# A change to a kernel

A Trainium2 kernel in raw Bass for eight cores. Each change is traced through the code before it is run; then its result is given, and at the end why.

## The inputs

The reference program's inputs, by name, type and shape, before any split over the cores:

~~~text
x: float32 [4, 512, 512]
ctx_1024: float32 [4, 512, 256]
g_xattn: float32 [2]
g_ffn: float32 [2]
L0_xattn_Wq: float32 [128, 256]
L0_xattn_bq: float32 [128]
L0_xattn_Wk: float32 [128, 256]
L0_xattn_bk: float32 [128]
L0_ffn_w_gate_up: float32 [4096, 512]
L0_ffn_w_down: float32 [512, 2048]
L1_xattn_Wq: float32 [512, 2048]
L1_xattn_Wk: float32 [256, 2048]
L1_xattn_Wv: float32 [256, 2048]
L1_xattn_Wo: float32 [2048, 512]
L1_xattn_gq: float32 [128]
L1_xattn_gk: float32 [128]
L1_ffn_gate_w: float32 [512, 8]
L1_ffn_w1: float32 [8, 512, 256]
L1_ffn_b1: float32 [8, 256]
L1_ffn_w2: float32 [8, 256, 512]
L1_ffn_b2: float32 [8, 512]
L1_ffn_shared_w1: float32 [512, 512]
L1_ffn_shared_b1: float32 [512]
L1_ffn_shared_w2: float32 [512, 512]
L1_ffn_shared_b2: float32 [512]
~~~

## The kernel

This version passes the check below. Parts that the changes do not touch are left out, as marked.

~~~python
from contextlib import ExitStack
import numpy as np
from concourse import mybir
F32 = mybir.dt.float32
F32R = mybir.dt.float32r
ALU = mybir.AluOpType
ACT = mybir.ActivationFunctionType
AX_X = mybir.AxisListType.X
CORES = 8
P = 128
B, S, D = 4, 512, 512
N = B * S // CORES
HALVES = S // N
T = N // P
SC = S // P
DC = D // P
CC = 256 // P
# ... lines 18 to 21 left out
H, HD = 16, 128
PAIRS = H // 2
QUADS = H // 4
E = 8
EXPERT_GROUPS = E + 2
EPS = 1e-5
TILE = 1024
COL_BQ, COL_BK, COL_GQ, COL_GK, COL_B1 = 4, 5, 6, 7, 8
NCOL = COL_B1 + EXPERT_GROUPS * IC
RAW_SLOTS, RING = 3, 4
WARM_UP, KEEP_WARM = 7, (6, 5)
# ... lines 33 to 42 stand in the diff
for _g in range(SWIGLU_GROUPS + 1):
    for _block in ([("g", _g), ("u", _g)] if _g < SWIGLU_GROUPS else []) + ([("d", _g - 1)] if _g else []):
        SWIGLU_ORDER += [_block] + SWIGLU_FILL.get(_block, [])
EVAC_ORDER = []
for _x in SWIGLU_ORDER:
    EVAC_ORDER.append(_x)
    if _x[0] in "gud" or (_x[0] == "K" and _x[2] == 3):
        EVAC_ORDER.append(("split", _x[:2]))
for _n in range(len(EVAC_ORDER) - 1, -1, -1):
    if EVAC_ORDER[_n][0] == "split":
        _m = _n + 1
# ... lines 54 to 65 stand in the diff
OUT_LAST = [(12, 1), (13, 1), (15, 0), (14, 1), (15, 1)]
OUT_ORDER = [x for h in range(1, H) for x in OUT_FIRST[h]] + OUT_LAST
QUERY_LEAD = 3
FIRST_RELEASES = {h: [("Wq", h // 2 + 1)] for h in range(1, 12, 2)}
SECOND_RELEASES = {h: [("Wo", h // 2 - 1)] for h in range(3, 10, 2)}
FIRST_RELEASES[14] = [("Wo", 4), ("Wq", 7)]
SECOND_RELEASES[15] = [("Wo", 5)]
ATTENTION_TILES = [("Wq", 1)] + [x for p in range(2, PAIRS) for x in (("Wq", p), ("Wo", p - 2))] + [
    ("Wo", PAIRS - 2), ("Wo", PAIRS - 1)]
EXPERT_TILES = [("w1", 0)] + [x for g in range(1, EXPERT_GROUPS) for x in (("w1", g), ("w2", g - 1))] + [
# ... lines 76 to 82 stand in the diff
    return LO_ON_VECTOR[:i + 1].count(LO_ON_VECTOR[i])
def wo_count(h, t):
    return OUT_ORDER.index((h, t)) + 1
def kv_at(task):
    return KV_TASKS.index(task)
def kv_done(n):
    return KV_BANK[:n + 1].count(KV_BANK[n])
def kv_count(kind, task):
    return [x[0] for x in KV_TASKS[:kv_at(task) + 1]].count(kind)
def three(nc, out, a_hi, a_lo, b_hi, b_lo, first, last):
    nc.tensor.matmul(out, a_hi, b_hi, start=first, stop=False)
    nc.tensor.matmul(out, a_hi, b_lo, start=False, stop=False)
    return nc.tensor.matmul(out, a_lo, b_hi, start=False, stop=last)
# ... lines 96 to 99 left out
def build(nc, x_in, ctx_in, wa_in, wkv_in, wb_in, wc_in, wd_in, cols_in, gate_in, b2_in, out):
    ctx = ExitStack()
    with ctx:
        def sb(name, shape, dt=F32):
            return ctx.enter_context(nc.sbuf_tensor(name, shape, dt))
        def sem(name):
            return ctx.enter_context(nc.semaphore(name))
        X = sb("X", [P, T, D])
        XN = sb("XN", [P, T, D])
        P32 = XN
        RAW = sb("RAW", [P, RAW_SLOTS, TILE])
        SQ = sb("SQ", [P, 512])
        IDENT = sb("IDENT", [P, P])
        COLS = sb("COLS", [P, NCOL])
# ... lines 114 to 116 left out
        TG = sb("TG", [P, 4])
        GQK = sb("GQK", [P, 1])
        ONE = sb("ONE", [P, 2])
        WARM = sb("WARM", [P, 2])
# ... lines 121 to 126 left out
        SUMS = sb("SUMS", [P, SC])
        RSUM = sb("RSUM", [P, SC])
        NB = sb("NB", [P, T])
        SSK = sb("SSK", [P, SC, 4])
        RK = sb("RK", [P, SC, 4])
        VQ = sb("VQ", [P, 2 * T])
        SQ_Q = sb("SQ_Q", [P, 2 * HD])
        RQ = sb("RQ", [P, 2, 2, T])
        XTh = sb("XTh", [P, DC, N], F32R)
        XTl = sb("XTl", [P, DC, N], F32R)
# ... lines 137 to 140 left out
        KT = sb("KT", [P, H * 2 * S], F32R)
        V012 = sb("V012", [P, 3, 2, SC, 512], F32R)
        with nc.sbuf_tensor("WORK", [P, 4096], F32) as WORK:
            pass
        V3 = sb("V3", [P, 2, SC, 512], F32R)
        PS = ctx.enter_context(nc.psum_tensor("PS", [P, 8, 512], F32))
        CTh, CTl = (CP[:, k, :].rearrange("p (c n) -> p c n", c=CC) for k in range(2))
        PTh, PTl = (CP[:, k, :].rearrange("p (c n) -> p c n", c=SC) for k in range(2))
        K32 = WORK[:, 2048:4096].rearrange("p (t n) -> p t n", t=SC)
        def keys(h):
            return KT[:, 2 * S * h:2 * S * h + S], KT[:, 2 * S * h + S:2 * S * (h + 1)]
        def values(q):
            v = V012[:, q] if q < 3 else V3
            return v[:, 0], v[:, 1]
        warm = sem("warm")
        setup, cols_ld, x_ld, tanh_done, gqk_done = (sem(n) for n in ("setup", "cols_ld", "x_ld", "tanh_done", "gqk_done"))
        raw_ld = [sem(f"raw_ld{k}") for k in range(RAW_SLOTS)]
        w_hi, w_lo = sem("w_hi"), [sem("w_lo_pool"), sem("w_lo_vector")]
        ctx_ld = [sem(f"ctx_ld{c}") for c in range(CC)]
        ctx_hi, ctx_lo, wa_hi, wa_lo = (sem(n) for n in ("ctx_hi", "ctx_lo", "wa_hi", "wa_lo"))
# ... lines 161 to 168 stand in the diff
        g_mm, u_mm, silu, h32, h_hi, h_lo, d_mm, b_acc = (
            sem("b_" + n) for n in ("g_mm", "u_mm", "silu", "h32", "h_hi", "h_lo", "d_mm", "acc"))
        q_mm, q_cp, q_sq, qt_mm, q_hi, q_lo, vq, rq, s_mm, c_max, c_nb, c_exp, c_rsum, c_nrm, c_t_mm, c_t_hi, c_t_lo = (
            sem("c_" + n) for n in ("q_mm", "q_cp", "q_sq", "qt_mm", "q_hi", "q_lo", "vq", "rq", "s_mm", "max", "nb", "exp", "rsum", "nrm",
                                    "t_mm", "t_hi", "t_lo"))
        pv_mm, o_hi, o_lo, wo_mm, c_acc = (sem("c_" + n) for n in ("pv_mm", "o_hi", "o_lo", "wo_mm", "acc"))
        gate_ld, gate_hi, gate_lo, b2_hi, b2_lo, tri = (sem("d_" + n) for n in ("gate_ld", "gate_hi", "gate_lo", "b2_hi", "b2_lo", "tri"))
        lgt_mm, lgt, lg_mm, lg, gate_exp, gate_step, gates, gt_mm, gt_hi, gt_lo = (
            sem("d_" + n) for n in ("lgt_mm", "lgt", "lg_mm", "lg", "gate_exp", "gate_step", "gates", "gt_mm", "gt_hi", "gt_lo"))
        e1_mm, e32, e_hi, e_lo, e2_mm, d_acc, stored = (
            sem("d_" + n) for n in ("e1_mm", "e32", "e_hi", "e_lo", "e2_mm", "acc", "stored"))
        def tile_source(tile):
            kind, k = tile
            if kind in ("K", "V"):
# ... lines 183 to 185 left out
            if kind in ("Wq", "Wo"):
                return wc_in[k, ("Wq", "Wo").index(kind)]
            return wd_in[k, ("w1", "w2").index(kind)]
        def tile_done(tile):
            kind, k = tile
            return {"K": (kv_mm, 0), "V": (kv_mm, 0), "g": (g_mm, k + 1), "u": (u_mm, k + 1), "d": (d_mm, T * (k + 1)),
                    "Wq": (q_mm, 2 * k + 2), "Wo": (wo_mm, max(wo_count(2 * k + j, t) for j in range(2) for t in range(T)) if kind == "Wo" else 0), "w1": (e1_mm, IC * (k + 1)),
# ... lines 193 to 199 stand in the diff
        def wait_tile(pe, tile):
            i = TILE_AT[tile]
            pe.wait_ge(w_lo[LO_ON_VECTOR[i]], lo_count(i))
        def tile_hi(act, i):
            slot, loads = raw_of(i)
            act.wait_ge(raw_ld[slot], 16 * loads)
            if i >= RING:
                act.wait_ge(*tile_done(TILES[i - RING]))
            nc.scalar.activation(W_hi[:, i % RING, :], RAW[:, slot, :], ACT.Copy).then_inc(w_hi, 1)
        def tile_lo(eng, ops, i):
            eng.wait_ge(w_hi, i + 1)
            ops.tensor_tensor(W_lo[:, i % RING, :], RAW[:, raw_of(i)[0], :], f32(W_hi[:, i % RING, :]),
                              ALU.subtract).then_inc(w_lo[LO_ON_VECTOR[i]], 1)
        def lo_after(eng, ops, tile):
            i = TILE_AT[tile] + RING
            if i < len(TILES) and LO_ON_VECTOR[i] == (ops is nc.vector):
                tile_lo(eng, ops, i)
        def tile_after(act, tile):
# ... lines 218 to 224 stand in the diff
            nc.vector.bn_aggr(MV[:, t, :], ST[:, t, :]).then_inc(ln_mv, 1)
        def ln_rsqrt(pool, k):
            for t in range(T):
                pool.wait_ge(ln_mv, T * k + t + 1)
                nc.gpsimd.tensor_scalar(VE[:, t:t + 1], MV[:, t, 1:2], EPS, None, ALU.add).then_inc(ln_ve, 1)
                pool.wait_ge(ln_ve, T * k + t + 1)
                nc.gpsimd.tensor_tensor(RSTD[:, t:t + 1], VE[:, t:t + 1], NHALF[:, 0:1], ALU.pow).then_inc(ln_rstd, 1)
        def ln_scale(dve, k, t):
            dve.wait_ge(ln_rstd, T * k + t + 1)
            nc.vector.tensor_scalar(XN[:, t, :], X[:, t, :], MV[:, t, 0:1], RSTD[:, t:t + 1], ALU.subtract,
                                    ALU.mult).then_inc(ln_xn, 1)
        def ln_transpose(pe, k, t):
            pe.wait_ge(ln_xn, T * k + t + 1)
            for c in range(DC):
                last = nc.tensor.transpose(PS[:, LN_BANKS[k][t], c * P:(c + 1) * P], XN[:, t, c * P:(c + 1) * P], IDENT[:, :])
            last.then_inc(ln_tr, 1)
        def ln_tile(k, t):
            rows = slice(t * P, (t + 1) * P)
            return PS[:, LN_BANKS[k][t], :].rearrange("p (c n) -> p c n", c=DC), XTh[:, :, rows], XTl[:, :, rows]
        def ln_hi_part(act, k, t):
            bank, hi, _ = ln_tile(k, t)
            act.wait_ge(ln_tr, T * k + t + 1)
            nc.scalar.activation(hi, bank, ACT.Copy).then_inc(ln_hi, 1)
        def ln_lo_part(dve, k, t):
            bank, hi, lo = ln_tile(k, t)
            dve.wait_ge(ln_hi, T * k + t + 1)
            nc.vector.tensor_tensor(lo, bank, f32(hi), ALU.subtract).then_inc(ln_lo, 1)
        def kv_tensor(pe, task):
# ... lines 253 to 260 stand in the diff
                for c in range(SC):
                    pe.wait_ge(k_norm, SC * q + c + 1)
                    last = nc.tensor.transpose(PS[:, bank, c * P:(c + 1) * P], K32[:, c, t * HD:(t + 1) * HD], IDENT[:, :])
            else:
                wait_tile(pe, (kind, q))
                wh, wl = parts((kind, q))
                for c in range(CC):
                    rows = slice(t * P, (t + 1) * P)
                    last = three(nc, PS[:, bank, :], CTh[:, c, rows], CTl[:, c, rows], wh[:, c * 512:(c + 1) * 512],
                                 wl[:, c * 512:(c + 1) * 512], c == 0, c == CC - 1)
            last.then_inc(kv_mm, 1)
        def kv_scalar(act, task):
            kind, q, t = task
            n = kv_at(task)
# ... lines 275 to 281 stand in the diff
                nc.scalar.activation(values(q)[0][:, t, :], bank, ACT.Copy).then_inc(v_hi, 1)
        def kv_vector(dve, task):
            kind, q, t = task
# ... lines 285 to 300 stand in the diff
                nc.vector.scalar_tensor_tensor(kl, bank, GQK[:, 0:1], f32(kh), ALU.mult, ALU.subtract).then_inc(
                    kv_free[KV_BANK[n]], 1)
            else:
                vh, vl = values(q)
                dve.wait_ge(v_hi, kv_count("V", task))
# ... lines 306 to 312 stand in the diff
            pool.wait_ge(k_rms, n)
            k = K32[:, t, :].rearrange("p (h d) -> p h d", h=4)
            nc.gpsimd.tensor_tensor(k, k, RK[:, t, :].unsqueeze(2).to_broadcast([P, 4, HD]), ALU.mult).then_inc(k_norm, 1)
        AP32 = WORK[:, 0:2048].rearrange("p (t n) -> p t n", t=SC)
        APTh = KT[:, 8192:10240].rearrange("p (c m) -> p c m", c=SC)
        APTl = KT[:, 10240:12288].rearrange("p (c m) -> p c m", c=SC)
        QKh = KT[:, 12288:13312].rearrange("p (j n) -> p j n", j=2)
        QKl = KT[:, 13312:14336].rearrange("p (j n) -> p j n", j=2)
        WAh = KT[:, 14336:14848].rearrange("p (c n) -> p c n", c=CC)
        WAl = KT[:, 14848:15360].rearrange("p (c n) -> p c n", c=CC)
# ... lines 323 to 325 left out
        def head_parts(h):
            at = 2 * S * h
# ... lines 328 to 336 left out
        BIAS = [COLS[:, COL_BQ:COL_BQ + 1], COLS[:, COL_BK:COL_BK + 1]]
        A_QK_BANK = [2, 3]
        GATE_BANK, UP_BANK = [6, 4], [7, 5]
        Q_BANK, O_BANK, S_BANK, T_BANK = 2, 3, 4, 6
        LG_BANK, GT_BANK, E1_BANK, E2_BANK = 0, 1, [2, 3], [4, 6]
        Q32 = SQ
        LOG = SQ[:, 0:16].rearrange("p (t e) -> p t e", t=T)
        RANK = SQ[:, 16:32].rearrange("p (t e) -> p t e", t=T)
        GATES = SQ[:, 32:50].rearrange("p (t e) -> p t e", t=T)
        GS = SQ[:, 50:66].rearrange("p (t e) -> p t e", t=T)
        LGT = XN[0:E, 1, 0:N]
        LMAX, GSUM = SQ[:, 66:68], SQ[:, 68:70]
        CMP, CEQ = (SQ[:, 192 + 128 * k:320 + 128 * k].rearrange("p (t e j) -> p t e j", t=T, e=E) for k in range(2))
# ... lines 350 to 362 stand in the diff
                    if i >= RAW_SLOTS:
                        sp.wait_ge(w_lo[LO_ON_VECTOR[i - RAW_SLOTS]], lo_count(i - RAW_SLOTS))
                    sp.dma_start(RAW[:, raw_of(i)[0], :], tile_source(tile)).then_inc(raw_ld[raw_of(i)[0]], 16)
                    if tile == ("Wq", 0):
                        sp.dma_start(GATE_RAW[:, :, :], gate_in).then_inc(gate_ld, 16)
                        sp.dma_start(B2_RAW[:, :], b2_in).then_inc(gate_ld, 16)
                for n, (t, part) in enumerate(LAST_PARTS):
                    sp.wait_ge(d_acc, T * (EXPERT_GROUPS - 1) + n + 1)
                    sp.dma_start(out[t * P:(t + 1) * P, part], X[:, t, part]).then_inc(stored, 16)
                sp.wait_ge(stored, 16 * len(LAST_PARTS))
            @block.gpsimd
            def _(pool):
# ... lines 375 to 378 left out
                nc.gpsimd.memset(ONE[:, :], 1.0).then_inc(setup, 1)
# ... lines 380 to 385 left out
                def tile_after(tile):
                    lo_after(pool, nc.gpsimd, tile)
                def query_rms(p):
                    pool.wait_ge(q_sq, T * (p + 1))
                    nc.gpsimd.tensor_scalar(VQ[:, :], VQ[:, :], HD * EPS, None, ALU.add).then_inc(vq, 1)
                    pool.wait_ge(vq, p + 1)
                    if p >= 2:
# ... lines 393 to 408 stand in the diff
                    elif kind == "split":
                        if which[0] == ("d", SWIGLU_GROUPS - 2):
                            ln_rsqrt(pool, 2)
                        tile_after(which[0])
                tile_after(("V", 2))
                query_rms(0)
                tile_after(("Wq", 0))
                tile_after(("V", 3))
                for h in range(H):
                    if h % 2 and h + 1 < H:
                        query_rms((h + 1) // 2)
                    for tile in FIRST_RELEASES.get(h, []) + SECOND_RELEASES.get(h, []):
                        tile_after(tile)
                ln_rsqrt(pool, 3)
                tile_after(("Wo", PAIRS - 2))
                tile_after(("Wo", PAIRS - 1))
                for tile in EXPERT_TILES:
# ... lines 426 to 468 stand in the diff
                        act.wait_ge(d_mm, T * g)
                    nc.scalar.activation(QH[:, 0, :], H32, ACT.Copy).then_inc(h_hi, 1)
                for block_ in EVAC_ORDER:
                    kind, g = block_[:2]
                    if kind == "split":
                        tile_after(act, g)
                    elif kind == "g":
# ... lines 476 to 478 left out
                        nc.scalar.activation(SIL, PS[:, GATE_BANK[g % 2], :], ACT.Silu).then_inc(silu, 1)
# ... lines 480 to 487 left out
                def copy_queries(p, t):
# ... lines 489 to 492 left out
                    nc.scalar.activation(Q32[:, pair], PS[:, Q_BANK, pair], ACT.Copy).then_inc(q_cp, 1)
                def split_queries(p):
# ... lines 495 to 497 left out
                    nc.scalar.activation(QH[:, 0, :], PS[:, Q_BANK, :], ACT.Copy).then_inc(q_hi, 1)
                def exps(h, t):
# ... lines 500 to 502 left out
                    nc.scalar.activation(P32[:, t, :], PS[:, S_BANK + t, :], ACT.Exp, bias=NB[:, t:t + 1],
                                         scale=RQ[:, h // 2 % 2, h % 2, t:t + 1],
                                         accum_out=SUMS[:, t:t + 1]).then_inc(c_exp, 1)
                def head_hi(h):
                    act.wait_ge(pv_mm, h + 1)
                    nc.scalar.activation(head_parts(h)[0], PS[:, O_BANK, 0:N], ACT.Copy).then_inc(o_hi, 1)
# ... lines 509 to 513 left out
                tile_after(act, ("V", 2))
# ... lines 515 to 521 left out
                tile_after(act, ("Wq", 0))
# ... lines 523 to 526 left out
                tile_after(act, ("V", 3))
# ... lines 528 to 558 left out
                nc.scalar.activation(WARM[:, 0:1], ONE[:, 0:1], ACT.Gelu).then_inc(warm, 1)
                tile_after(act, ("Wo", PAIRS - 2))
                def expert_hi(g):
# ... lines 562 to 564 left out
                    nc.scalar.activation(EH[g % 2][0].rearrange("p i n -> p (i n)"), E32[g % 2], ACT.Copy).then_inc(e_hi, 1)
# ... lines 566 to 569 left out
                nc.scalar.activation(LGT, PS[0:E, GT_BANK, 0:N], ACT.Copy).then_inc(lgt, 1)
                for g in range(EXPERT_GROUPS):
                    if g >= 2:
                        act.wait_ge(e_lo, g - 1)
                    for i in range(IC):
# ... lines 575 to 578 left out
                        nc.scalar.activation(E32[g % 2][:, i * N:(i + 1) * N], PS[:, E1_BANK[g % 2], i * N:(i + 1) * N], ACT.Gelu,
                                             bias=COLS[:, b1:b1 + 1]).then_inc(e32, 1)
# ... lines 581 to 585 left out
                    if g == 3:
                        act.wait_ge(gt_mm, 1)
                        nc.scalar.activation(GTh, PS[0:E + 1, GT_BANK, 0:N], ACT.Copy).then_inc(gt_hi, 1)
                    if g:
                        tile_after(act, ("w2", g - 1))
            @block.vector
            def _(dve):
                dve.wait_ge(raw_ld[1], 16)
                nc.vector.tensor_copy(WAh.rearrange("p c n -> p (c n)"), RAW[:, 1, 0:512]).then_inc(wa_hi, 1)
                dve.wait_ge(wa_hi, 1)
                nc.vector.tensor_tensor(WAl.rearrange("p c n -> p (c n)"), RAW[:, 1, 0:512],
                                        f32(WAh.rearrange("p c n -> p (c n)")), ALU.subtract).then_inc(wa_lo, 1)
                for c in range(CC):
# ... lines 599 to 608 stand in the diff
                for j in range(2):
# ... lines 610 to 658 stand in the diff
                late_keys = [("KT", QUADS - 1, j) for j in (2, 3)]
                for block_ in EVAC_ORDER:
                    kind, g = block_[:2]
                    if block_ in late_keys:
                        continue
                    if kind == "split":
                        lo_after(dve, nc.vector, g)
                    elif kind == "u":
# ... lines 667 to 670 left out
                        nc.vector.tensor_tensor(H32, SIL, PS[:, UP_BANK[g % 2], :], ALU.mult).then_inc(h32, 1)
# ... lines 672 to 691 left out
                def query_sums(p, t):
# ... lines 693 to 698 left out
                    for j in range(2):
                        q = Q32[:, (2 * t + j) * HD:(2 * t + j + 1) * HD]
                        last = nc.vector.scalar_tensor_tensor(SQ_Q[:, j * HD:(j + 1) * HD], q, 1.0, q, ALU.mult, ALU.mult,
                                                              accum_out=VQ[:, j * T + t:j * T + t + 1])
# ... lines 703 to 793 left out
                def gate_weights():
                    dve.wait_ge(gate_exp, 1)
                    rows = [P, T, E]
# ... lines 797 to 807 left out
                def add_expert(g):
                    for n, (t, part) in enumerate(expert_parts(g)):
# ... lines 810 to 812 left out
                        gate = TG[:, 3:4] if g in (0, EXPERT_GROUPS - 1) else GS[:, t, g - 1:g]
                        nc.vector.scalar_tensor_tensor(X[:, t, part], PS[:, expert_bank(g, n), part], gate, X[:, t, part],
                                                       ALU.mult, ALU.add).then_inc(d_acc, 1)
# ... lines 816 to 830 left out
            def _(pe):
                def keep_warm(products, bank):
                    for _ in range(products):
                        nc.tensor.matmul(PS[:, bank, 0:P], IDENT[:, :], IDENT[:, :], start=True, stop=True)
                pe.wait_ge(setup, 4)
                keep_warm(WARM_UP, 0)
                for c in range(CC):
                    for sem_, value, w, rows in ((ctx_hi, c + 1, WAh, CTh), (wa_lo, 1, WAl, CTh), (ctx_lo, c + 1, WAh, CTl)):
                        pe.wait_ge(sem_, value)
                        if c == 0:
                            pe.wait_ge(wa_hi, 1)
                        for j in range(2):
                            last = nc.tensor.matmul(PS[:, A_QK_BANK[j], :], w[:, c, j * P:(j + 1) * P], rows[:, c, :],
# ... lines 844 to 882 stand in the diff
                    kind, g = block_[:2]
                    if kind in ("K", "KT"):
                        kv_tensor(pe, block_)
                        continue
                    wait_tile(pe, block_)
                    wh, wl = parts(block_)
                    if kind == "d":
                        pe.wait_ge(h_lo, g + 1)
                        for t in range(T):
                            rows = slice(t * P, (t + 1) * P)
                            for i in range(IC):
                                last = three(nc, PS[:, t, :], Hh[:, i, rows], Hl[:, i, rows], wh[:, i * D:(i + 1) * D],
                                             wl[:, i * D:(i + 1) * D], g == 0 and i == 0, g == SWIGLU_GROUPS - 1 and i == IC - 1)
                            last.then_inc(d_mm, 1)
# ... lines 897 to 899 left out
                    bank = (GATE_BANK if kind == "g" else UP_BANK)[g % 2]
                    for i in range(IC):
                        for c in range(DC):
                            w = slice(c * GCOLS + i * P, c * GCOLS + (i + 1) * P)
                            last = three(nc, PS[:, bank, i * N:(i + 1) * N], wh[:, w], wl[:, w], XTh[:, c, :], XTl[:, c, :],
                                         c == 0, c == DC - 1)
                    last.then_inc(g_mm if kind == "g" else u_mm, 1)
                def queries(p, t):
# ... lines 908 to 911 left out
                    wait_tile(pe, ("Wq", p))
                    wh, wl = parts(("Wq", p))
                    rows = slice(t * P, (t + 1) * P)
                    for c in range(DC):
                        w = slice(c * 2 * HD, (c + 1) * 2 * HD)
                        last = three(nc, PS[:, Q_BANK, t * 2 * HD:(t + 1) * 2 * HD], XTh[:, c, rows], XTl[:, c, rows], wh[:, w],
                                     wl[:, w], c == 0, c == DC - 1)
                    last.then_inc(q_mm, 1)
                def queries_t(p):
                    pe.wait_ge(q_cp, T * (p + 1))
                    for j in range(2):
                        for t in range(T):
                            last = nc.tensor.transpose(PS[:, Q_BANK, j * N + t * P:j * N + (t + 1) * P],
                                                       Q32[:, (2 * t + j) * HD:(2 * t + j + 1) * HD], IDENT[:, :])
                    last.then_inc(qt_mm, 1)
                def scores(h):
                    kh, kl = keys(h)
                    pe.wait_ge(q_lo, h // 2 + 1)
                    for t in range(T):
                        if h:
                            pe.wait_ge(c_exp, T * (h - 1) + t + 1)
                        rows = slice(t * P, (t + 1) * P)
                        three(nc, PS[:, S_BANK + t, :], Qh[:, h % 2, rows], Ql[:, h % 2, rows], kh, kl, True, True).then_inc(s_mm, 1)
                def probs_t(h):
                    for j in range(2):
                        if h:
                            pe.wait_ge(c_t_lo, 2 * (h - 1) + j + 1)
                        for c in range(2):
                            for t in range(T):
                                if j == 0:
                                    pe.wait_ge(c_nrm, T * h + t + 1)
                                last = nc.tensor.transpose(PS[:, T_BANK + j, c * N + t * P:c * N + (t + 1) * P],
                                                           P32[:, t, (2 * j + c) * P:(2 * j + c + 1) * P], IDENT[:, :])
                        last.then_inc(c_t_mm, 1)
                def heads_out(h):
# ... lines 947 to 952 left out
                    for c in range(SC):
                        pe.wait_ge(c_t_lo, 2 * h + c // 2 + 1)
                        last = three(nc, PS[:, O_BANK, 0:N], vh[:, c, d], vl[:, c, d], PTh[:, c, :], PTl[:, c, :], c == 0,
                                     c == SC - 1)
                    last.then_inc(pv_mm, 1)
                def out_product(h, t):
# ... lines 959 to 962 left out
                    rows = slice(t * P, (t + 1) * P)
# ... lines 964 to 996 left out
                def expert_in(g):
# ... lines 998 to 1001 left out
                    for i in range(IC):
                        for c in range(DC):
                            w = slice(c * GCOLS + i * P, c * GCOLS + (i + 1) * P)
                            last = three(nc, PS[:, E1_BANK[g % 2], i * N:(i + 1) * N], wh[:, w], wl[:, w], XTh[:, c, :],
                                         XTl[:, c, :], c == 0, c == DC - 1)
                        last.then_inc(e1_mm, 1)
                def expert_out(g):
# ... lines 1009 to 1013 left out
                    for n, (t, part) in enumerate(expert_parts(g)):
                        rows = slice(t * P, (t + 1) * P)
# ... lines 1016 to 1019 left out
                        for i in range(IC):
                            w = slice(i * D + part.start, i * D + part.stop)
                            last = three(nc, PS[:, expert_bank(g, n), part], hh[:, i, rows], hl[:, i, rows], wh[:, w], wl[:, w],
                                         i == 0, i == IC - 1 and not last_g)
                        if last_g:
                            last = three(nc, PS[:, expert_bank(g, n), part], GTh[:, rows], GTl[:, rows], B2h[:, part],
# ... lines 1026 to 1094 left out
~~~

## The check

Each version is built for the chip and then run in the instruction-level simulator with its race detector on. The run must end, and the outputs must be finite and agree with the reference within bounds. A version can fail by a data race, a semaphore race, a deadlock, NaN or inf, wrong values, a read of memory that it has not written, or a refusal by the build. The simulator fills memory that was never written with NaN and refuses most reads of bytes that still belong to an earlier tile.

## Change 1, to the kernel above

~~~diff
--- before.py
+++ after.py
@@ -33,10 +33,10 @@
 SWIGLU_FILL = {
     ("u", 1): [("KT", 0, 0), ("KT", 0, 1)], ("d", 0): [("KT", 0, 2), ("KT", 0, 3)],
     ("g", 2): [("K", 1, 0), ("K", 1, 1)], ("u", 2): [("K", 1, 2), ("K", 1, 3)],
-    ("u", 3): [("KT", 1, 0), ("KT", 1, 1)], ("d", 2): [("KT", 1, 2), ("KT", 1, 3)],
-    ("g", 4): [("K", 2, 0), ("K", 2, 1)], ("u", 4): [("K", 2, 2), ("K", 2, 3)],
-    ("u", 5): [("KT", 2, 0), ("KT", 2, 1)], ("d", 4): [("KT", 2, 2), ("KT", 2, 3)],
-    ("g", 6): [("K", 3, 0), ("K", 3, 1)], ("u", 6): [("K", 3, 2), ("K", 3, 3)],
+    ("d", 2): [("KT", 1, 0), ("KT", 1, 1)], ("g", 4): [("KT", 1, 2), ("KT", 1, 3), ("K", 2, 0)],
+    ("u", 4): [("K", 2, 1), ("K", 2, 2)], ("d", 3): [("K", 2, 3)],
+    ("d", 4): [("KT", 2, 0), ("KT", 2, 1)], ("g", 6): [("KT", 2, 2), ("KT", 2, 3), ("K", 3, 0)],
+    ("u", 6): [("K", 3, 1), ("K", 3, 2)], ("d", 5): [("K", 3, 3)],
     ("d", 6): [("KT", 3, j) for j in range(4)],
 }
 SWIGLU_ORDER = []
@@ -54,12 +54,12 @@
         while _m < len(EVAC_ORDER) and EVAC_ORDER[_m][0] == "KT":
             _m += 1
         EVAC_ORDER.insert(_m - 1, EVAC_ORDER.pop(_n))
-HEAD_FILL = [[("V", 0, 0)], [("V", 0, 1), ("V", 0, 2)], [("V", 0, 3)], [("K", 0, t) for t in range(4)],
-             [("V", 1, t) for t in range(4)]]
+HEAD_FILL = [("V", 0, t) for t in range(4)] + [("V", 1, t) for t in range(4)] + [("K", 0, t) for t in range(4)]
+HEAD_BANKS = [0, 1, 2, 3, 0, 1, 4, 5, 0, 1, 0, 1]
 GAP_FILL = [("V", 2, t) for t in range(4)] + [("V", 3, t) for t in range(4)]
-KV_TASKS = [x for x in sum(HEAD_FILL, []) + SWIGLU_ORDER + GAP_FILL if x[0] in ("K", "KT", "V")]
+KV_TASKS = [x for x in HEAD_FILL + SWIGLU_ORDER + GAP_FILL if x[0] in ("K", "KT", "V")]
 GAP_BANKS = [2, 3, 6, 7] + [2, 3, 6, 7, 3, 6, 7, 3]
-KV_BANK = [0] + [2 + n % 2 for n in range(1, len(KV_TASKS) - len(GAP_BANKS))] + GAP_BANKS
+KV_BANK = HEAD_BANKS + [2 + n % 2 for n in range(len(KV_TASKS) - len(HEAD_BANKS) - len(GAP_BANKS))] + GAP_BANKS
 OUT_FIRST = {h: [(h - 1, t) for t in range(T)] for h in range(1, H)}
 for _h, _late in ((9, []), (10, []), (11, []), (12, []), (13, [(8, 1), (9, 1)]), (14, [(10, 1)]), (15, [(11, 1)])):
     OUT_FIRST[_h] = [(_h - 1, 0)] + _late
@@ -76,7 +76,7 @@
     ("w2", EXPERT_GROUPS - 1)]
 LAST_PARTS = [(t, slice(0, D)) for t in range(T - 1)] + [(T - 1, slice(n * D // 2, (n + 1) * D // 2)) for n in range(2)]
 SWIGLU_TILES = [(x[0], x[1]) for x in SWIGLU_ORDER if x[0] in "gud" or (x[0] in ("K", "V") and x[2] == 3)]
-TILES = [("V", 0), ("K", 0), ("V", 1)] + SWIGLU_TILES + [("V", 2), ("Wq", 0), ("V", 3)] + ATTENTION_TILES + EXPERT_TILES
+TILES = [("V", 0), ("V", 1), ("K", 0)] + SWIGLU_TILES + [("V", 2), ("Wq", 0), ("V", 3)] + ATTENTION_TILES + EXPERT_TILES
 TILE_AT = {tile: i for i, tile in enumerate(TILES)}
 LO_ON_VECTOR = [tile[0] in ("g", "d", "w2") or tile in (("V", 0), ("K", 1), ("K", 2), ("V", 2)) for tile in TILES]
 def lo_count(i):
@@ -161,8 +161,9 @@
         ln_stat, ln_mv, ln_ve, ln_rstd, ln_xn, ln_tr, ln_hi, ln_lo = (
             sem("ln_" + n) for n in ("stat", "mv", "ve", "rstd", "xn", "tr", "hi", "lo"))
         kv_mm = sem("kv_mm")
-        kv_free = {bank: sem(f"kv_free{bank}") for bank in (0, 2, 3, 6, 7)}
-        k_sum, k_eps, k_rms, k_norm, v_hi, kt_hi = (sem(n) for n in ("k_sum", "k_eps", "k_rms", "k_norm", "v_hi", "kt_hi"))
+        kv_free = {bank: sem(f"kv_free{bank}") for bank in range(8)}
+        k_cp, k_sq, k_eps, k_rms, k_norm, v_hi, kt_hi = (
+            sem(n) for n in ("k_cp", "k_sq", "k_eps", "k_rms", "k_norm", "v_hi", "kt_hi"))
         a_qk_mm, a_qk_hi, a_qk_lo, a_e_mm, a_max, a_exp, a_rsum, a_nrm, a_t_mm, a_t_hi, a_t_lo, a_o_mm, a_acc = (
             sem("a_" + n) for n in ("qk_mm", "qk_hi", "qk_lo", "e_mm", "max", "exp", "rsum", "nrm", "t_mm", "t_hi", "t_lo",
                                     "o_mm", "acc"))
@@ -193,7 +194,7 @@
                     "w2": (e2_mm, T * (k + 1))}[kind] if kind not in ("K", "V") else (kv_mm, kv_at((kind, k, 3)) + 1)
         def raw_of(i):
             slot = (i + 2) % RAW_SLOTS
-            return slot, (i + 2) // RAW_SLOTS + (slot > 0)
+            return slot, (i + 2) // RAW_SLOTS + (slot == 1)
         def parts(tile):
             slot = TILE_AT[tile] % RING
             return W_hi[:, slot, :], W_lo[:, slot, :]
@@ -218,7 +219,8 @@
             i = TILE_AT[tile] + RING
             if i < len(TILES):
                 tile_hi(act, i)
-        LN_BANKS = [[0, 1], [4, 5], [4, 5], [4, 5]]
+        LN_BANKS = [[2, 3], [6, 7], [4, 5], [4, 5]]
+        MIX_BANK = 2
         def ln_stats(dve, k, t):
             nc.vector.bn_stats(ST[:, t, :], X[:, t, :]).then_inc(ln_stat, 1)
             dve.wait_ge(ln_stat, T * k + t + 1)
@@ -253,8 +255,10 @@
             kind, q, t = task
             n = kv_at(task)
             bank = KV_BANK[n]
-            if n in (1, 2):
+            if task in (("V", 0, 2), ("V", 0, 3)):
                 pe.wait_ge(a_qk_lo, 2)
+            if task in (("V", 1, 2), ("V", 1, 3)):
+                pe.wait_ge(a_t_lo, t - 1)
             if kv_done(n) > 1:
                 pe.wait_ge(kv_free[bank], kv_done(n) - 1)
             if kind == "KT":
@@ -275,7 +279,11 @@
             act.wait_ge(kv_mm, n + 1)
             bank = PS[:, KV_BANK[n], :]
             if kind == "K":
-                nc.scalar.activation(K32[:, t, :], bank, ACT.Copy).then_inc(kv_free[KV_BANK[n]], 1)
+                if q:
+                    act.wait_ge(kt_hi, 4 * q)
+                nc.scalar.activation(K32[:, t, :], bank, ACT.Copy).then_inc(k_cp, 1)
+                act.wait_ge(k_cp, SC * q + t + 1)
+                nc.scalar.activation(bank, bank, ACT.Square).then_inc(k_sq, 1)
             elif kind == "KT":
                 nc.scalar.activation(keys(4 * q + t)[0], bank, ACT.Copy, scale=GQK[:, 0:1]).then_inc(kt_hi, 1)
             else:
@@ -285,16 +293,11 @@
             n = kv_at(task)
             bank = PS[:, KV_BANK[n], :]
             if kind == "K":
-                dve.wait_ge(kv_free[KV_BANK[n]], kv_done(n))
+                dve.wait_ge(k_sq, SC * q + t + 1)
                 if q:
                     dve.wait_ge(k_rms, SC * (q - 1) + t + 1)
-                if q or t:
-                    dve.wait_ge(k_sum, SC * q + t)
-                for h in range(4):
-                    k = K32[:, t, h * HD:(h + 1) * HD]
-                    last = nc.vector.scalar_tensor_tensor(SQ[:, h * HD:(h + 1) * HD], k, 1.0, k, ALU.mult, ALU.mult,
-                                                          accum_out=SSK[:, t, h:h + 1])
-                last.then_inc(k_sum, 1)
+                nc.vector.tensor_reduce(SSK[:, t, :], bank.rearrange("p (h d) -> p h d", h=4), AX_X, ALU.add).then_inc(
+                    kv_free[KV_BANK[n]], 1)
             elif kind == "KT":
                 kh, kl = keys(4 * q + t)
                 dve.wait_ge(kt_hi, kv_count("KT", task))
@@ -306,7 +309,8 @@
                 nc.vector.tensor_tensor(vl[:, t, :], bank, f32(vh[:, t, :]), ALU.subtract).then_inc(kv_free[KV_BANK[n]], 1)
         def k_scale(pool, q, t):
             n = SC * q + t + 1
-            pool.wait_ge(k_sum, n)
+            at = kv_at(("K", q, t))
+            pool.wait_ge(kv_free[KV_BANK[at]], kv_done(at))
             nc.gpsimd.tensor_scalar(SSK[:, t, :], SSK[:, t, :], HD * EPS, None, ALU.add).then_inc(k_eps, 1)
             pool.wait_ge(k_eps, n)
             nc.gpsimd.tensor_tensor(RK[:, t, :], SSK[:, t, :], NHALF[:, 0:4], ALU.pow).then_inc(k_rms, 1)
@@ -350,13 +354,12 @@
         with nc.Block() as block:
             @block.sync
             def _(sp):
+                sp.dma_start(RAW[:, 0, 0:S], ctx_in[:, 0:S]).then_inc(ctx_ld[0], 16)
                 sp.dma_start(RAW[:, 1, 0:512], wa_in).then_inc(raw_ld[1], 16)
-                for c in range(CC):
-                    sp.dma_start(RAW[:, 0, c * S:(c + 1) * S], ctx_in[:, c * S:(c + 1) * S]).then_inc(ctx_ld[c], 16)
-                sp.dma_start(X[:, :, :], x_in.rearrange("(t p) d -> p t d", p=P)).then_inc(x_ld, 16)
-                sp.dma_start(COLS[:, :], cols_in).then_inc(cols_ld, 16)
+                sp.dma_start(RAW[:, 0, S:2 * S], ctx_in[:, S:2 * S]).then_inc(ctx_ld[1], 16)
                 for i, tile in enumerate(TILES):
                     if i == 1:
+                        sp.dma_start(X[:, :, :], x_in.rearrange("(t p) d -> p t d", p=P)).then_inc(x_ld, 16)
                         sp.wait_ge(ctx_lo, CC)
                     if i == 2:
                         sp.wait_ge(wa_lo, 1)
@@ -393,16 +396,13 @@
                         pool.wait_ge(c_exp, T * 2 * (p - 1))
                     nc.gpsimd.tensor_tensor(RQ[:, p % 2].rearrange("p h t -> p (h t)"), VQ[:, :], NHALF[:, 0:2 * T],
                                             ALU.pow).then_inc(rq, 1)
+                tile_lo(pool, nc.gpsimd, 1)
                 ln_rsqrt(pool, 0)
-                for i in range(RING):
-                    if not LO_ON_VECTOR[i]:
-                        tile_lo(pool, nc.gpsimd, i)
+                tile_lo(pool, nc.gpsimd, 2)
                 tile_after(("V", 0))
                 ln_rsqrt(pool, 1)
-                tile_after(("K", 0))
                 for t in range(SC):
                     k_scale(pool, 0, t)
-                tile_after(("V", 1))
                 for kind, *which in EVAC_ORDER:
                     if kind == "K":
                         k_scale(pool, *which)
@@ -426,43 +426,52 @@
                     tile_after(tile)
             @block.scalar
             def _(act):
+                act.dma_start(COLS[:, :], cols_in).then_inc(cols_ld, 16)
                 for c in range(CC):
                     act.wait_ge(ctx_ld[c], 16)
                     nc.scalar.activation(CTh[:, c, :], RAW[:, 0, c * S:(c + 1) * S], ACT.Copy).then_inc(ctx_hi, 1)
                 act.wait_ge(cols_ld, 16)
                 nc.scalar.activation(TG[:, :], COLS[:, 0:4], ACT.Tanh).then_inc(tanh_done, 1)
-                tile_hi(act, 0)
                 for j in range(2):
                     act.wait_ge(a_qk_mm, j + 1)
                     nc.scalar.activation(QKh[:, j, :], PS[:, A_QK_BANK[j], :], ACT.Identity, bias=BIAS[j]).then_inc(a_qk_hi, 1)
-                kv_scalar(act, HEAD_FILL[0][0])
-                tile_hi(act, 1)
-                for t in range(SC):
+                tile_hi(act, 0)
+                def attention_exp(t):
                     act.wait_ge(a_max, t + 1)
                     nc.scalar.activation(AP32[:, t, :], PS[:, 4 + t, :], ACT.Exp, bias=NMAX[:, t:t + 1],
                                          accum_out=SUMS[:, t:t + 1]).then_inc(a_exp, 1)
-                for t in range(T):
-                    ln_hi_part(act, 0, t)
-                for task in HEAD_FILL[1]:
-                    kv_scalar(act, task)
-                for c in range(SC):
+                def attention_hi(c):
                     act.wait_ge(a_t_mm, c + 1)
                     nc.scalar.activation(APTh[:, c, :], PS[:, 4 + c, :], ACT.Copy).then_inc(a_t_hi, 1)
-                for task in HEAD_FILL[2]:
-                    kv_scalar(act, task)
+                attention_exp(0)
+                attention_exp(1)
+                tile_hi(act, 1)
+                attention_exp(2)
+                attention_exp(3)
+                kv_scalar(act, ("V", 0, 0))
+                kv_scalar(act, ("V", 0, 1))
                 tile_hi(act, 2)
+                kv_scalar(act, ("V", 0, 2))
+                kv_scalar(act, ("V", 0, 3))
+                for c in range(SC):
+                    attention_hi(c)
+                kv_scalar(act, ("V", 1, 0))
+                for t in range(T):
+                    ln_hi_part(act, 0, t)
+                kv_scalar(act, ("V", 1, 1))
                 tile_hi(act, 3)
                 tile_after(act, ("V", 0))
-                for task in HEAD_FILL[3]:
-                    kv_scalar(act, task)
-                for t in range(T):
-                    ln_hi_part(act, 1, t)
-                kv_scalar(act, HEAD_FILL[4][0])
+                kv_scalar(act, ("V", 1, 2))
+                kv_scalar(act, ("V", 1, 3))
+                tile_after(act, ("V", 1))
+                kv_scalar(act, ("K", 0, 0))
+                kv_scalar(act, ("K", 0, 1))
+                ln_hi_part(act, 1, 0)
+                kv_scalar(act, ("K", 0, 2))
+                ln_hi_part(act, 1, 1)
+                kv_scalar(act, ("K", 0, 3))
+                nc.scalar.activation(WARM[:, 0:1], ONE[:, 0:1], ACT.Silu).then_inc(warm, 1)
                 tile_after(act, ("K", 0))
-                for task in HEAD_FILL[4][1:]:
-                    kv_scalar(act, task)
-                nc.scalar.activation(WARM[:, 0:1], ONE[:, 0:1], ACT.Silu).then_inc(warm, 1)
-                tile_after(act, ("V", 1))
                 def hidden_hi(g):
                     act.wait_ge(h32, g + 1)
                     if g:
@@ -599,10 +608,6 @@
                     dve.wait_ge(ctx_hi, c + 1)
                     nc.vector.tensor_tensor(CTl[:, c, :], RAW[:, 0, c * S:(c + 1) * S], f32(CTh[:, c, :]),
                                             ALU.subtract).then_inc(ctx_lo, 1)
-                dve.wait_ge(x_ld, 16)
-                for t in range(T):
-                    ln_stats(dve, 0, t)
-                tile_lo(dve, nc.vector, 0)
                 dve.wait_ge(cols_ld, 16)
                 nc.vector.tensor_scalar(GQK[:, :], COLS[:, COL_GQ:COL_GQ + 1], COLS[:, COL_GK:COL_GK + 1], float(np.sqrt(HD)),
                                         ALU.mult, ALU.mult).then_inc(gqk_done, 1)
@@ -610,49 +615,61 @@
                     dve.wait_ge(a_qk_hi, j + 1)
                     nc.vector.scalar_tensor_tensor(QKl[:, j, :], PS[:, A_QK_BANK[j], :], BIAS[j], f32(QKh[:, j, :]),
                                                    ALU.add, ALU.subtract).then_inc(a_qk_lo, 1)
-                for t in range(T):
-                    ln_scale(dve, 0, t)
-                kv_vector(dve, HEAD_FILL[0][0])
-                for t in range(SC):
+                tile_lo(dve, nc.vector, 0)
+                def attention_max(t):
                     dve.wait_ge(a_e_mm, t + 1)
                     nc.vector.tensor_reduce(NMAX[:, t:t + 1], PS[:, 4 + t, :], AX_X, ALU.max, negate=True).then_inc(a_max, 1)
-                for t in range(SC):
+                def attention_norm(t):
                     dve.wait_ge(a_exp, t + 1)
                     nc.vector.reciprocal(RSUM[:, t:t + 1], SUMS[:, t:t + 1]).then_inc(a_rsum, 1)
                     dve.wait_ge(a_rsum, t + 1)
                     nc.vector.tensor_scalar(AP32[:, t, :], AP32[:, t, :], RSUM[:, t:t + 1], None, ALU.mult).then_inc(a_nrm, 1)
-                for t in range(T):
-                    ln_lo_part(dve, 0, t)
-                for task in HEAD_FILL[1]:
-                    kv_vector(dve, task)
+                for t in range(SC):
+                    attention_max(t)
+                attention_norm(0)
+                attention_norm(1)
+                dve.wait_ge(x_ld, 16)
+                ln_stats(dve, 0, 0)
+                attention_norm(2)
+                attention_norm(3)
+                ln_stats(dve, 0, 1)
+                kv_vector(dve, ("V", 0, 0))
+                kv_vector(dve, ("V", 0, 1))
+                ln_scale(dve, 0, 0)
+                kv_vector(dve, ("V", 0, 2))
+                ln_scale(dve, 0, 1)
+                kv_vector(dve, ("V", 0, 3))
                 for c in range(SC):
                     dve.wait_ge(a_t_hi, c + 1)
                     nc.vector.tensor_tensor(APTl[:, c, :], PS[:, 4 + c, :], f32(APTh[:, c, :]), ALU.subtract).then_inc(a_t_lo, 1)
-                for task in HEAD_FILL[2]:
-                    kv_vector(dve, task)
+                for t in range(T):
+                    ln_lo_part(dve, 0, t)
+                kv_vector(dve, ("V", 1, 0))
+                kv_vector(dve, ("V", 1, 1))
                 tile_lo(dve, nc.vector, 3)
-                lo_after(dve, nc.vector, ("V", 0))
-                def residual(t, done, value, gate, acc):
+                def residual(t, done, value, gate, acc, bank=0):
                     dve.wait_ge(done, value)
-                    nc.vector.scalar_tensor_tensor(X[:, t, :], PS[:, t, :], TG[:, gate:gate + 1], X[:, t, :], ALU.mult,
+                    nc.vector.scalar_tensor_tensor(X[:, t, :], PS[:, bank + t, :], TG[:, gate:gate + 1], X[:, t, :], ALU.mult,
                                                    ALU.add).then_inc(acc, 1)
                 dve.wait_ge(tanh_done, 1)
-                for t in range(T):
-                    residual(t, a_o_mm, t + 1, 0, a_acc)
-                    dve.wait_ge(a_acc, t + 1)
-                    ln_stats(dve, 1, t)
-                for t in range(T):
-                    ln_scale(dve, 1, t)
-                for task in HEAD_FILL[3][:2]:
-                    kv_vector(dve, task)
-                for t in range(T):
-                    ln_lo_part(dve, 1, t)
-                for task in HEAD_FILL[4][:2]:
-                    kv_vector(dve, task)
+                residual(0, a_o_mm, 1, 0, a_acc, MIX_BANK)
+                dve.wait_ge(a_acc, 1)
+                ln_stats(dve, 1, 0)
+                kv_vector(dve, ("V", 1, 2))
+                ln_scale(dve, 1, 0)
+                kv_vector(dve, ("V", 1, 3))
+                residual(1, a_o_mm, 2, 0, a_acc, MIX_BANK)
+                dve.wait_ge(a_acc, 2)
+                ln_stats(dve, 1, 1)
+                kv_vector(dve, ("K", 0, 0))
+                ln_scale(dve, 1, 1)
+                ln_lo_part(dve, 1, 0)
+                kv_vector(dve, ("K", 0, 1))
+                ln_lo_part(dve, 1, 1)
+                lo_after(dve, nc.vector, ("V", 1))
+                kv_vector(dve, ("K", 0, 2))
+                kv_vector(dve, ("K", 0, 3))
                 lo_after(dve, nc.vector, ("K", 0))
-                for task in HEAD_FILL[3][2:] + HEAD_FILL[4][2:]:
-                    kv_vector(dve, task)
-                lo_after(dve, nc.vector, ("V", 1))
                 def hidden_lo(g):
                     dve.wait_ge(h_hi, g + 1)
                     nc.vector.tensor_tensor(QH[:, 1, :], H32, f32(QH[:, 0, :]), ALU.subtract).then_inc(h_lo, 1)
@@ -844,39 +861,43 @@
                                                     start=c == 0 and sem_ is ctx_hi, stop=c == CC - 1 and sem_ is ctx_lo)
                             if c == CC - 1 and sem_ is ctx_lo:
                                 last.then_inc(a_qk_mm, 1)
-                kv_tensor(pe, HEAD_FILL[0][0])
-                pe.wait_ge(a_qk_lo, 2)
+                for sem_, value, q, k in ((a_qk_hi, 2, QKh, QKh), (a_qk_lo, 1, QKl, QKh), (a_qk_lo, 2, QKh, QKl)):
+                    pe.wait_ge(sem_, value)
+                    for t in range(SC):
+                        last = nc.tensor.matmul(PS[:, 4 + t, :], q[:, 0, t * P:(t + 1) * P], k[:, 1, :], start=sem_ is a_qk_hi,
+                                                stop=k is QKl)
+                        if k is QKl:
+                            last.then_inc(a_e_mm, 1)
                 for t in range(SC):
-                    rows = slice(t * P, (t + 1) * P)
-                    three(nc, PS[:, 4 + t, :], QKh[:, 0, rows], QKl[:, 0, rows], QKh[:, 1, :], QKl[:, 1, :], True,
-                          True).then_inc(a_e_mm, 1)
-                pe.wait_ge(kv_free[0], 1)
-                for t in range(T):
-                    ln_transpose(pe, 0, t)
-                for task in HEAD_FILL[1]:
-                    kv_tensor(pe, task)
-                pe.wait_ge(a_nrm, SC)
+                    kv_tensor(pe, ("V", 0, t))
                 for c in range(SC):
                     for t in range(SC):
+                        if c == 0:
+                            pe.wait_ge(a_nrm, t + 1)
                         last = nc.tensor.transpose(PS[:, 4 + c, t * P:(t + 1) * P], AP32[:, t, c * P:(c + 1) * P], IDENT[:, :])
                     last.then_inc(a_t_mm, 1)
-                for task in HEAD_FILL[2]:
-                    kv_tensor(pe, task)
-                for t in range(T):
-                    pe.wait_ge(ln_lo, T)
+                kv_tensor(pe, ("V", 1, 0))
+                kv_tensor(pe, ("V", 1, 1))
+                for t in range(T):
+                    pe.wait_ge(kv_free[LN_BANKS[0][t]], 1)
+                    ln_transpose(pe, 0, t)
+                kv_tensor(pe, ("V", 1, 2))
+                kv_tensor(pe, ("V", 1, 3))
+                for t in range(T):
+                    pe.wait_ge(ln_lo, t + 1)
                     rows = slice(t * P, (t + 1) * P)
                     for c in range(DC):
                         if t == 0:
                             pe.wait_ge(a_t_lo, c + 1)
-                        last = three(nc, PS[:, t, :], XTh[:, c, rows], XTl[:, c, rows], APTh[:, c, :], APTl[:, c, :], c == 0,
-                                     c == DC - 1)
+                        last = three(nc, PS[:, MIX_BANK + t, :], XTh[:, c, rows], XTl[:, c, rows], APTh[:, c, :], APTl[:, c, :],
+                                     c == 0, c == DC - 1)
                     last.then_inc(a_o_mm, 1)
-                for task in HEAD_FILL[3]:
-                    kv_tensor(pe, task)
-                for t in range(T):
-                    ln_transpose(pe, 1, t)
-                for task in HEAD_FILL[4]:
-                    kv_tensor(pe, task)
+                kv_tensor(pe, ("K", 0, 0))
+                kv_tensor(pe, ("K", 0, 1))
+                ln_transpose(pe, 1, 0)
+                kv_tensor(pe, ("K", 0, 2))
+                ln_transpose(pe, 1, 1)
+                kv_tensor(pe, ("K", 0, 3))
                 pe.wait_ge(ln_lo, T * 2)
                 pe.wait_ge(a_acc, T)
                 for block_ in SWIGLU_ORDER:
~~~

### Trace

1. The hunks, in order.
 - `SWIGLU_FILL` moves KT and K tasks between blocks.
 - `HEAD_FILL` becomes a flat list, `HEAD_BANKS` is new, and `KV_BANK` is rebuilt.
 - `TILES` swaps ("K", 0) and ("V", 1).
 - `kv_free` covers eight banks; `k_sum` gives way to `k_cp` and `k_sq`.
 - `raw_of` adds `(slot == 1)` instead of `(slot > 0)`.
 - `LN_BANKS` and `MIX_BANK` change.
 - `kv_tensor` gets new bank waits; the K path squares inside PSUM and reduces on the Vector engine; `k_scale` waits on `kv_free`.
 - The Sync DMAs are reordered, and COLS moves to the Scalar queue.
 - The Pool head loses three lines and two `tile_after` calls and gains two `tile_lo` calls.
 - The Scalar, Vector and Tensor heads are reordered.

2. Task banks. `HEAD_BANKS` has 12 entries. `KV_TASKS` has 12 head tasks, 12 K tasks, 16 KT tasks and 8 V tasks, so 48. `GAP_BANKS` has 12, so the middle gets 24 and the list has 48 entries. Banks 4 and 5 now appear in tasks 6 and 7, and `range(8)` supplies their semaphores. The lengths agree.

3. Do the new head banks overwrite live data?
 - ("V", 0, 2) and ("V", 0, 3) use banks 2 and 3 after `a_qk_lo` reaches 2, which is the last Vector read of those banks.
 - ("V", 1, 2) uses bank 4 with `a_t_lo >= 1`, and ("V", 1, 3) uses bank 5 with `a_t_lo >= 2`. Those are chunks 0 and 1 of the transposed probabilities.
 - `ln_transpose(pe, 0, t)` goes to banks 2 and 3 after `kv_free[2]` and `kv_free[3]` reach 1.
 - The mix product reuses them after `ln_lo >= t + 1`.
 - `ln_transpose(pe, 1, t)` uses banks 6 and 7. By then the mix loop has waited `a_t_lo` up to 4, so chunks 2 and 3 have been read.

 The bank suspicion closes on these waits.

4. The K path. Scalar copies the bank to `K32`, waits `k_cp` at `SC * q + t + 1`, then writes `Square` back into the same bank as fp32. The Trainium skill's PSUM page allows 4-byte Scalar writes there. Vector waits `k_sq`, reduces into `SSK`, then raises `kv_free`; `k_scale` waits `kv_free[KV_BANK[at]]` at `kv_done(at)`. For ("K", 0, 0), bank 0 has earlier tasks V00 and V10, so the count is 3. Overwriting `K32` for q = 1 waits `kt_hi >= 4`, which follows the four transposes that read it. Each access is ordered and legal.

5. `raw_of`, by hand, against the loads the Sync engine issues.
 - Slot 0: ctx uses `ctx_ld`, not `raw_ld[0]`. i = 1 gives 3 // 3 + 0 = 1, and i = 4 gives 2. Correct.
 - Slot 1: wa raises `raw_ld[1]` first. i = 2 gives 4 // 3 + 1 = 2, and i = 5 gives 3. Correct.
 - Slot 2: i = 0 gives (0 + 2) // 3 = 0 plus False, so 0. i = 3 gives 1, where the tile is the second load of that slot.

 The old `slot > 0` gave 1 and 2 for slot 2. So slot 2 counts one load too few.

6. Does anything else order tile 0? `tile_hi(act, 0)` runs `act.wait_ge(raw_ld[slot], 16 * loads)`, which is `raw_ld[2] >= 0` and passes at once. It then reads `RAW[:, 2, :]`. The write is the Sync engine's `sp.dma_start(RAW[:, raw_of(i)[0], :], tile_source(tile)).then_inc(raw_ld[raw_of(i)[0]], 16)`.
 - Scalar's earlier waits are on `ctx_ld`, `cols_ld` and `a_qk_mm`. They cover ctx, COLS and wa, not this DMA.
 - The DMA is issued after the second ctx load, but the Trainium skill's DMA page says completion is not FIFO per issuing engine and only the full increment shows that the data has landed. A finished ctx load therefore proves nothing about tile 0.
 - `tile_lo(dve, nc.vector, 0)` waits only `w_hi >= 1` and reads the same slot.

 The write of tile 0 and both reads have no ordering between them, on any schedule.

7. The same slot later. i = 3 waits `raw_ld[2] >= 16`, which tile 0's load already meets, while tile 3's DMA may be in flight. Its issue waits only for tile 0's `w_lo`, so the pair repeats the fault for every third tile: i = 6 waits 32 against a third load needing 48.

8. Pool releases. ("K", 0) is now index 2, so its release makes tile 6. `SWIGLU_TILES` starts g0, u0, g1, u1, so index 6 is ("u", 1), whose `LO_ON_VECTOR` is False. Pool makes tiles 1, 2 and 4 (through `tile_after(("V", 0))`), but the removed lines held `tile_after(("K", 0))` and `tile_after(("V", 1))`. Vector's `lo_after(dve, nc.vector, ("K", 0))` does nothing for tile 6. ("V", 1) leads to tile 5, g1, which Vector does make.

9. Does a later Pool step cover tile 6? `EVAC_ORDER` splits name only blocks of `SWIGLU_ORDER`, and ("K", 0) is not there. The next Pool tile is 9, ("u", 2), after ("g", 1). It needs `w_hi >= 10`; Scalar's copy of tile 9 needs slot 2's count for i = 9, which is 3 loads (48). The weakened count can be met by loads 0, 3 and 6, so that wait alone does not block. The Tensor engine's wait for ("u", 1) is `w_lo_pool >= 4` (tiles 1, 2, 4, 6), and tile 9 could supply the fourth increment if Scalar reaches it. The Sync engine's load of tile 9 needs that same fourth increment. At best the low part of u1 is never written; later Pool counts then stay one short. This is a second fault, reached well after the head.

10. Other head order. The Sync engine's load of tile 1 still waits `ctx_lo` at 2, and tile 2 still waits `wa_lo`. X is loaded before the first `ln_stats`, which waits `x_ld`. The scores' three passes wait `a_qk_hi` 2, then `a_qk_lo` 1 and 2, with each bank started once. These close.

11. Ranking. The unordered read of `RAW` slot 2 comes at tile 0, before the first V product, and exists on every schedule. If the load lands late, the read would meet unwritten bytes, but tile 0's load is issued fourth and the read follows the ctx splits and query-key products, so the data has probably landed and the detector is the likely reporter. The missing Pool tile would stall or corrupt the run much later. The forecast is a data race on `RAW` slot 2, with the stall as the main alternative.

Verdict before the run: it fails with a data race (chance of passing: 2 in 100).

### Result

The version failed with a data race.

~~~text
RaceCondition: Single-core race (core 0)
READ(RAW) without proper synchronization with prior op WRITE(RAW) that updates raw_ld2 to 16, but this READ only waited on raw_ld2 >= 0. The prior op is SDMA packets on HWDGE queue of SP (qSPDynamicHW) engines 0,1,2,3,4,5,6,7,8,9,10,11,12,13,14,15 (#3 on engine 0).
Prior Instruction I-55 :  SP DMACopy out=[dt.float32@RAW_set+2048:[[3072, 128], [1, 1024]]] in=[dt.float32@wkv_set+131072:[[1024, 128], [1, 1024]]] queue=qSPDynamicHW mode=Copy oob_is_err=True cce_op=AluOpType.bypass single_packet=False ant_dge_precooked=True  update:S[raw_ld2]+=16
Current Instruction I-467 : ACT Activation wait:S[raw_ld2]>=0 out=[dt.float32r@W_hi_set:[[4096, 128], [1, 1024]]] in=[dt.float32@RAW_set+2048:[[3072, 128], [1, 1024]], 0, 1, 0] func=ActivationFunctionType.Copy  update:S[w_hi]++1
~~~

## Trying a fix

Steps 5 and 6 found it: this core's `Activation` on tile 0 waits `raw_ld2>=0`, while the `SP DMACopy` raises it to 16. Slot 2 needs `(slot > 0)` back. Steps 8 and 9 found the missing release: Pool needs `tile_after(("K", 0))` for tile 6.

~~~diff
--- before.py
+++ after.py
@@ -195,5 +195,5 @@
         def raw_of(i):
             slot = (i + 2) % RAW_SLOTS
-            return slot, (i + 2) // RAW_SLOTS + (slot == 1)
+            return slot, (i + 2) // RAW_SLOTS + (slot > 0)
         def parts(tile):
             slot = TILE_AT[tile] % RING
@@ -404,4 +404,5 @@
                 for t in range(SC):
                     k_scale(pool, 0, t)
+                tile_after(("K", 0))
                 for kind, *which in EVAC_ORDER:
                     if kind == "K":
~~~

Tiles 0, 3 and 6 now wait 16, 32 and 48 on `raw_ld[2]`, so each read follows its load. Pool makes tiles 1, 2, 4 and 6 in order. Its new wait, `w_hi >= 7`, needs Scalar to finish ("K", 0, 3), which needs nothing from Pool after `ln_rsqrt(pool, 1)`, so no cycle appears. The remaining risk is a hidden fault in the reordered heads or the moved SWIGLU fills, though the bank counts traced by hand close. Chance of passing: 84 in 100.

The patched version passed the check.

The run confirms that both hunks together pass, though not on a chip; neither was tested alone, so the need for the Pool line rests on steps 8 and 9. The patch cures the race and keeps the new head order, banks and fills. It takes back two details: the edit to `raw_of`, and the removal of one of Pool's two `tile_after` calls. That call now follows all four `k_scale(pool, 0, t)` calls.

## Why change 1 failed

The rule comes from the code and the message: where nothing else orders a read behind the load, the read must wait until the load's own increment is counted. The added 1 belongs to slots 1 and 2, since slot 1 has the weight load before the tiles and slot 2 starts at i = 0, where the quotient is still 0. The starting kernel's `(slot > 0)` protected both.

A chip is exposed too; an early load would merely hide the fault.

The trace in hindsight. Steps 5 and 6 decided it: no other wait orders the read behind the load.

The result settles the slot-2 doubt for tile 0. Step 7's repeats at tiles 3 and 6 were not reached, since the first race stopped the check; by the code they wait 16 and 32 where 32 and 48 are needed.

Steps 8 and 9 named a second fault, which no run showed alone. The patched version does not have it. Its Pool tiles up to index 6 recount as 1, 2, 4 and 6.

To carry over. When a change edits the formula that turns a ring index into a semaphore count, compute it for the first use of every slot: a wait for zero protects nothing. When tiles are reordered, check that the engine assigned to each tile's low part still makes it.
